# A change to a kernel

A Trainium2 kernel in raw Bass. Each change is traced through the code before it is run; then its result is given, and at the end why.

## The inputs

From the reference program:

~~~python
kernel_name = 'mk_gps_d1_gnn_r8_5b1157'
~~~

The reference program's inputs, by name, type and shape:

~~~text
x: float32 [1250, 768]
src: int32 [40000]
dst: int32 [40000]
edge_type_3: int32 [40000]
L0_gnn_W1: float32 [3, 768, 768]
L0_gnn_q1: float32 [768, 4]
L0_gnn_k1: float32 [768, 4]
L0_gnn_b1: float32 [768]
L0_gnn_W2: float32 [3, 768, 768]
L0_gnn_q2: float32 [768, 1]
L0_gnn_k2: float32 [768, 1]
L0_gnn_b2: float32 [768]
L0_mix_W_qkv: float32 [768, 2304]
L0_mix_b_qkv: float32 [2304]
L0_mix_W_out: float32 [768, 768]
L0_mix_b_out: float32 [768]
L0_ffn_weight_t: int8 [768, 768]
L0_ffn_bias: float32 [768]
~~~

## The kernel

This version passes the check below. Parts that the changes do not touch are left out, as marked.

~~~python
from contextlib import ExitStack
import concourse.bass as bass
from concourse import mybir
F32 = mybir.dt.float32
F16 = mybir.dt.float16
BF16 = mybir.dt.bfloat16
I32 = mybir.dt.int32
I8 = mybir.dt.int8
U16 = mybir.dt.uint16
ALU = mybir.AluOpType
ACT = mybir.ActivationFunctionType
AX = mybir.AxisListType
ds = bass.ds
P = 128
N = 1250
D = 768
E = 40000
R = 3
H = 4
HD = D // H
K6 = D // P
NB = -(-N // P)
NPAD = NB * P
TAIL = N - (NB - 1) * P
WD = 42
WK = WD * R
NW = -(-N // WD)
ND = NW * WD
DB = 3 * WD
NDB = ND // DB
DTAIL = N - (NDB - 1) * DB
ET = 125
# ... lines 33 to 41 left out
NRG = 4
RG = NPAD // NRG
BIG = -1e30
GW = 2 * DB
WN = 21
NWN = ND // WN
KN = WN * R
QN = NB * KN
QH = QN // 2
NTAB = 64
GN = GW // WN
NG = ND // GW
# ... lines 54 to 56 left out
PW = 25
# ... lines 58 to 60 left out
def build(nc, x, src, dst, et, W1, q1, k1, b1, W2, q2, k2, b2, Wqkv, bqkv, Wo, bo, wf, bf, W1t, W2t, out):
    ctx = ExitStack()
    with ctx:
        def sem(name):
            return ctx.enter_context(nc.semaphore(name))
        base = 16512
        used = [base]
# ... lines 68 to 74 left out
        def place(name, shape, dt, offset):
            return nc.alloc_sbuf_tensor_at(name, shape, dt, offset=base + KEEP + -(-offset // 32) * 32)
# ... lines 77 to 81 left out
        neg_w = keep("neg_w", [P, NWN], F32, 4)
        kcol = keep("kcol", [P, NB, R * H], F32, 4)
        kcol_leak = keep("kcol_leak", [P, NB, R * H], F32, 4)
        mkt = keep("mkt", [P, H, NW], F32, 4)
# ... lines 86 to 103 left out
        assert used[0] <= base + KEEP, used
# ... lines 105 to 114 left out
        ev_t = [place(f"ev_t{j}", [P, CW], F32, 166400 + 1536 * j) for j in range(2)]
        ev_m = [place(f"ev_m{j}", [P, CW], F32, 169600 + 1536 * j) for j in range(2)]
        yt_hi = place("yt_hi", [P, K6, NPAD], F16, 98304)
        yt_lo = place("yt_lo", [P, K6, NPAD], F16, 98304 + 15360)
        q_t = [place(f"q_t{j}", [P, RG], F32, 129024 + 1280 * j) for j in range(2)]
        q_m = [place(f"q_m{j}", [P, RG], F32, 131584 + 1280 * j) for j in range(2)]
        kvd = place("kvd", [P, K6, P], F32, 134144)
        spread = place("spread", [2 * K6, K6, P], F32, 137216)
        rden = place("rden", [2 * K6, NPAD], F32, 129024)
        rbc = [place(f"rbc{j}", [P, RG], F32, 140288 + 1280 * j) for j in range(2)]
        yv = [place(f"yv{j}", [P, RG], F32, 142848 + 1280 * j) for j in range(2)]
# ... lines 126 to 131 stand in the diff
        b2_bc0 = place("b2_bc0", [P, D], F32, 173056)
        oh_q = place("oh_q", [P, OHS, QN], F16, 190720)
        oh_p = place("oh_p", [P, OHS, P], F16, 200800)
        cb = [place(f"cb{j}", [P, QN], U16, 185344 + 1280 * j) for j in range(2)]
        cc_ = [place(f"cc{j}", [P, QN], U16, 145408 + 1280 * j) for j in range(2)]
        ev = [place(f"ev{j}", [P, CW], F32, 67584 + 1536 * j) for j in range(2)]
        ev2 = [place(f"ev2_{j}", [P, 2, CW], F16, 67584 + 1536 * j) for j in range(2)]
        hn = [place(f"hn{j}", [P, NDB, CW], F32, 72288 + 15360 * j) for j in range(2)]
        kq2 = place("kq2", [2 * R, NPAD], F32, 82944)
        CT = place("CT", [P, NWN, NB, R, WN], U16, 127008)
        assert 127008 + NWN * QN * 2 <= 202900
        mt = [place(f"mt{j}", [P, NB, WK], BF16, 70656 + 2528 * j) for j in range(2)]
        mb = [place(f"mb{j}", [P, ND], BF16, 86816 + 2560 * j) for j in range(2)]
        kbc = place("kbc", [P, H, ND], F32, 91936)
        tt_junk = [place(f"tt_junk{j}", [P, ND], BF16, 112096 + 2528 * j) for j in range(H // 2)]
# ... lines 147 to 151 left out
        tbc = place("tbc", [P, 3, 2, NTAB], F32, 108864)
        srow = place("srow", [NTAB, 2, NT], F32, 110400)
        wlo = place("wlo", [NTAB, 2], F32, 112960)
        tix = place("tix", [NTAB, 2, NT], F32, 112992)
        ovl = place("ovl", [NTAB, NT], F32, 115552)
        wrk = place("wrk", [NTAB, NT], F32, 116832)
        tab = place("tab", [NTAB, 8], F32, 118112)
        tabi = place("tabi", [NTAB, 4], I32, 118144)
        ltri = place("ltri", [NTAB, NTAB], F32, 118176)
        e_blk = place("e_blk", [P, 3, ET], F32, 118432)
# ... lines 162 to 168 stand in the diff
        mx = place("mx", [32, H, WD], F32, 113376)
        mx2 = place("mx2", [32, H, WD], F32, 114048)
        tq = place("tq", [32, 2, R * H, WD], F32, 114720)
        xrh = [place(f"xrh{j}", [P, R, NB, XH], F32, (72288, 0)[j]) for j in range(2)]
        qbc = [place(f"qbc{j}", [P, 2, ND], F32, 95456 + 10080 * j) for j in range(2)]
        vb = [place(f"vb{j}", [P, ND], F32, 23168 + 5056 * j) for j in range(2)]
        tb = [place(f"tb{j}", [P, ND], F32, 33280 + 5056 * j) for j in range(2)]
        pf = [place(f"pf{j}", [P, ND + 4], F32, 43392 + 5056 * j) for j in range(2)]
        he = place("he", [P, NDB, HD + 1], F32, 53760)
        he_z = place("he_z", [P, NDB, 1], F32, 123296)
# ... lines 179 to 190 left out
        kbc2 = place("kbc2", [P, ND], F32, 101568)
        mb2 = [place(f"mb2_{j}", [P, ND], BF16, 106624 + 2560 * j) for j in range(2)]
        tt_junk2 = [place(f"tt_junk2_{j}", [P, ND], BF16, 111744 + 2560 * j) for j in range(2)]
        qr2 = place("qr2", [32, R, WD], F32, 116864)
        mr2 = place("mr2", [32, 1, WK], F32, 117376)
        al_2 = place("al_2", [32, R, 1, WD], F32, 117888)
        al2_2 = place("al2_2", [32, R, 1, WD], F32, 118400)
        mx_2 = place("mx_2", [32, 1, WD], F32, 118912)
        mx2_2 = place("mx2_2", [32, 1, WD], F32, 119104)
        tq2 = place("tq2", [32, 2, R, WD], F32, 119296)
# ... lines 201 to 208 left out
        ps = ctx.enter_context(nc.psum_tensor("ps", [P, 8, 512], F32))
# ... lines 210 to 216 left out
        kq_d = scratch("kq_d", (2 * R * H, NPAD), F32)
        kq2_d = scratch("kq2_d", (2 * R, NPAD), F32)
        mb_d = scratch("mb_d", (NW, WK, ND), BF16)
        ct_d = scratch("ct_d", (P, NWN, QN), U16)
        tab_d = scratch("tab_d", (1, 4 * NTAB), I32)
        tq_d = scratch("tq_d", (2, R * H, ND), F32)
        tq2_d = scratch("tq2_d", (2, R, ND), F32)
        h_d = scratch("h_d", (ND, D), F32)
        y_d = scratch("y_d", (ND, D), F32)
# ... lines 226 to 246 left out
        g_free = sem("g_free")
# ... lines 248 to 261 left out
        y_v = sem("y_v")
# ... lines 263 to 265 left out
        acc_out = sem("acc_out")
# ... lines 267 to 272 left out
        kc_done = sem("kc_done")
        kc_free = sem("kc_free")
        kl_done = sem("kl_done")
        kr_done = sem("kr_done")
        kr_out = sem("kr_out")
        kq_st = sem("kq_st")
        e_in = sem("e_in")
        e_step = sem("e_step")
        e_const = sem("e_const")
        e_tr = sem("e_tr")
        e_row = sem("e_row")
# ... lines 284 to 290 stand in the diff
        oh_free = sem("oh_free")
        ct_cnt = sem("ct_cnt")
        ct_ev = sem("ct_ev")
        ct_out = [sem(f"ct_out{j}") for j in range(2)]
        ct_in = [sem(f"ct_in{j}") for j in range(2)]
        mt_done = sem("mt_done")
        mt_tr = sem("mt_tr")
        mb_done = sem("mb_done")
        mb_out = [sem(f"mb_out{j}") for j in range(2)]
        mk_step = sem("mk_step")
        qr_in = sem("qr_in")
        t_tr = sem("t_tr")
        t_step = sem("t_step")
        tq_st = sem("tq_st")
# ... lines 305 to 350 left out
        def weights_free(eng, c):
            if c < C_Q:
                eng.wait_ge(g_done, NB * (c + 1))
            elif c < C_O:
                eng.wait_ge(q_done, 3 * NRG * (c - C_Q + 1))
# ... lines 356 to 358 left out
        def w1_segments():
            out, p = [], 0
            while p < NW // 2:
                def chunk(w):
                    return 2 * w // NB if w < PW else None
                q = p + 1
                while q < NW // 2 and q not in (1, NW // 2 - 1) and (chunk(2 * q), chunk(2 * q + 1)) == (chunk(2 * p), chunk(2 * p + 1)):
# ... lines 366 to 369 left out
        def window(eng, w, with_tile0=True):
            tile0 = eng.value_load(tabrow[0:1, ds(4 * w, 1)], min_val=0, max_val=NP - 3) if with_tile0 else None
            count = eng.value_load(tabrow[0:1, ds(4 * w + 1, 1)], min_val=3, max_val=NP)
            first = eng.value_load(tabrow[0:1, ds(4 * w + 2, 1)], min_val=0, max_val=NWN * NP)
            return tile0, count, first
        W_K, W_V, W_Q, W_A = 0, 2 * (NB // 2), 6 * (NB // 2), 6 * (NB // 2) + 2 * K6 + 1
        def att_window(n):
            return W_A + n - n // 4 if n % 4 != 3 and W_A + n - n // 4 < NWN else None
# ... lines 378 to 380 left out
        def load_windows(sp, w0, w1, which):
            sp.dma_start(CT[:, w0:w1, :, :, :].rearrange("p w a r d -> p (w a r d)"),
                         ct_d[:, w0:w1, :].rearrange("p w n -> p (w n)")).then_inc(ct_in[which], 16)
        def splittable(p1):
            return min(2 * R, min(4 * p1, 2 * PW) // NB + 2)
        def store_xr(sp, m, i, j):
            r, h0 = m // 2, m % 2 * 2
            sp.dma_start(xr_d[h0:h0 + 2, r, ds(i, 1), :, :].rearrange("h o p n -> p (o h) n"),
                         ev[j][:, :].rearrange("p (h n) -> p h n", h=2)).then_inc(ev_out[j], 16)
# ... lines 390 to 396 left out
        def load_table(sp, i):
            sp.dma_start(qbc[i % 2][:, :, :], tq_d[:, i % R * H + i // R, :].unsqueeze(0).to_broadcast([P, 2, ND])).then_inc(qb_in[i % 2], 16)
# ... lines 399 to 401 left out
        def store_h(sp, h, parts=(0, 1)):
# ... lines 403 to 412 left out
        def load_q2(sp, g):
            sp.dma_start(qb2[g % 2][:, :, :, :].rearrange("p s r d -> p (s r) d"),
                         tq2_d[:, :, g * GW:(g + 1) * GW].rearrange("s r d -> (s r) d").unsqueeze(0).to_broadcast([P, 2 * R, GW])
# ... lines 416 to 424 left out
        def store_out(sp, b):
            rows = DB if b < NDB - 1 else DTAIL
            sp.wait_ge(f_out, 2 * b + 2)
            sp.dma_start(out[b * DB:b * DB + rows, :], fx[0:rows, b, :]).then_inc(fo_st, 16)
        block = ctx.enter_context(nc.Block())
        @block.sync
        def _(sp):
            for a, arr in enumerate((src, dst, et)):
                rows = arr.rearrange("(t e) -> t e", e=ET)
                sp.dma_start(e_int[:, 0:2, a, :], rows[0:2 * P, :].rearrange("(c p) e -> p c e", p=P)).then_inc(e_in, 16)
                sp.dma_start(e_int[0:NT - 2 * P, 2, a, :], rows[2 * P:NT, :]).then_inc(e_in, 16)
# ... lines 436 to 438 left out
            sp.dma_start(bk_bc[:, :], bqkv[D:3 * D].unsqueeze(0).to_broadcast([P, 2 * D])).then_inc(bias_in, 16)
            sp.dma_start(bq_col[:, :], bqkv[0:D].rearrange("(k p) -> p k", p=P), allow_slow_non_contiguous=True).then_inc(bias_in, 16)
            sp.dma_start(bsum[:, :], bo.unsqueeze(0).to_broadcast([P, D])).then_inc(bias_in, 16)
            sp.dma_start(b2_bc0[:, :], b2.unsqueeze(0).to_broadcast([P, D])).then_inc(bias_in, 16)
# ... lines 443 to 455 left out
            for c in range(2):
                if c == 1:
                    chunk_load(4)
                with sp.Fori(0, NB // 2) as ii:
                    store_window(sp, W_K + c * (NB // 2) + ii, cb, 0)
            for c in range(2):
                chunk_load(5 + c)
                with sp.Fori(0, NB // 2) as ii:
# ... lines 464 to 488 left out
            for n in range(K6 * NRG):
                if att_window(n) is not None:
                    store_window(sp, att_window(n), cc_, (att_window(n) - W_A) % 2)
                if n % 2 and WT_TILES // 2 + 9 + n // 2 < WT_TILES:
                    wq_load(WT_TILES // 2 + 9 + n // 2)
            sp.wait_ge(kr_out, NRG)
            sp.dma_start(kq_d[:, :], kq[:, :]).then_inc(kq_st, 16)
            for m in range(2):
                weights_load(sp, m)
            sp.wait_ge(kq_st, 16)
# ... lines 499 to 519 stand in the diff
            for p0, p1, chunk in w1_segments():
                with sp.Fori(p0, p1) as wi:
                    for jw in range(2):
                        w = 2 * wi + jw
                        sp.wait_ge(mb_done, w + 3)
                        sp.dma_start(mb_d[ds(w, 1), :, :].rearrange("o p n -> (o p) n"), mb[jw][0:WK, :]).then_inc(mb_out[jw], 16)
                        if chunk[jw] is not None:
                            for j in range(2):
                                sp.wait_ge(g_free, 6 * NB + 2 * w + j + 3)
                                store_xr(sp, chunk[jw], 2 * w + j - NB * chunk[jw], j)
# ... lines 530 to 552 stand in the diff
            for h in range(H):
                if h >= 2:
                    sp.wait_ge(mm_done, (h - 1) * R * NB + 2)
                loads = ((1,), (), (2,), (3,))[h]
                for r in range(R):
                    i = h * R + r
                    if i >= 2:
                        sp.wait_ge(x_done, (i - 1) * NB)
                        sp.wait_ge(y_exp, (i - 1) * NB)
                    if i >= 1:
                        load_table(sp, i)
# ... lines 564 to 578 left out
            sp.wait_ge(kr_out, 2 * NRG)
            sp.dma_start(kq2_d[:, :], kq2[:, :]).then_inc(kq2_st, 16)
            sp.wait_ge(kq2_st, 16)
            for u in range(2):
                for r in range(R):
                    sp.dma_start(kbc2[u * KN + r * WN:u * KN + (r + 1) * WN, :],
                                 kq2_d[R + r, 0:ND].unsqueeze(0).to_broadcast([WN, ND])).then_inc(k2_in, 16)
            sp.dma_start(qr2[0:NW, :, :], kq2_d[0:R, 0:ND].rearrange("a (w d) -> w a d", d=WD)).then_inc(q2_in, 16)
# ... lines 587 to 590 left out
            for m in range(2 * R):
# ... lines 592 to 597 left out
                with sp.Fori(0, NB // 2) as ii:
                    if M2_0 <= m < M2_0 + 3:
                        for jw in range(2):
                            w = 2 * (NB // 2 * (m - M2_0) + ii) + jw
                            sp.wait_ge(mk2_step, 2 * w + 1)
                            sp.dma_start(mb2[jw][0:WK, :], mb_d[ds(w, 1), :, :].rearrange("o p n -> (o p) n")).then_inc(mb_in[jw], 16)
                    for j in range(2):
                        sp.wait_ge(g_free, (12 + m) * NB + 2 * ii + j + 3)
                        store_x2(sp, m, 2 * ii + j, j)
                if m == 2 * R - 2:
                    sp.wait_ge(t_step, 28)
                    sp.dma_start(tq2_d.rearrange("s a (w d) -> w (s a) d", d=WD), tq2[0:NW, :, :, :].rearrange("w s a d -> w (s a) d")).then_inc(tq_st, 16)
                    sp.wait_ge(tq_st, 32)
# ... lines 611 to 633 left out
            sp.dma_start(bf_bc[:, :], bf.unsqueeze(0).to_broadcast([P, D])).then_inc(wf_in, 16)
# ... lines 635 to 638 left out
        def _(pool):
# ... lines 640 to 648 left out
            pool.affine_select(out=ident[:, :], in_=ident[:, :], compare_op=ALU.not_equal, fill=1.0, base=0,
                               pattern=[[-1, P]], channel_multiplier=1).then_inc(consts_done, 1)
            pool.wait_ge(consts_done, 3)
            pool.tensor_copy(ident16[:, :], ident[:, :]).then_inc(consts_done, 1)
            pool.iota(wlo[:, :], [[KN - 1, 2]], base=0, channel_multiplier=KN, allow_small_or_imprecise_dtypes=True)
            pool.iota(tix[:, 0, :].rearrange("p (t u) -> p t u", u=2), [[1, NP], [0, 2]], base=1, channel_multiplier=0, allow_small_or_imprecise_dtypes=True)
            pool.iota(tix[:, 1, :].rearrange("p (t u) -> p t u", u=2), [[1, NP], [0, 2]], base=1000, channel_multiplier=0, allow_small_or_imprecise_dtypes=True)
            pool.affine_select(out=ltri[:, :], in_=ones[0:NTAB, 0:NTAB], compare_op=ALU.is_gt, fill=0.0, base=0,
                               pattern=[[1, NTAB]], channel_multiplier=-1).then_inc(e_const, 1)
            pool.iota(patf[:, :].rearrange("p (a r d) -> p a r d", a=NB, r=R), [[A_STEP, NB], [1, R], [R, WN]], base=0, channel_multiplier=0,
                      allow_small_or_imprecise_dtypes=True)
            pool.iota(iota_l[:, :], [[1, P]], base=0, channel_multiplier=0, allow_small_or_imprecise_dtypes=True)
            pool.iota(neg_w[:, :], [[-KN, NWN]], base=0, channel_multiplier=0, allow_small_or_imprecise_dtypes=True)
# ... lines 662 to 667 left out
            def rstd_part(j, n, mean_var, out, rows=P):
                pool.wait_ge(mv_done, n + 1)
                pool.tensor_tensor(vare[0:rows, j, :], mean_var[0:rows, 1:2], cst[0:rows, 0:1], ALU.add).then_inc(vare_done, 1)
                pool.wait_ge(vare_done, n + 1)
                pool.tensor_tensor(out[0:rows, :], vare[0:rows, j, :], cst[0:rows, 1:2], ALU.pow).then_inc(rstd_done, 1)
            with pool.Fori(0, NB // 2) as ii:
# ... lines 674 to 681 left out
            with pool.Fori(0, NB) as i:
                pool.tensor_tensor(sub(X, i), sub(X, i), bsum[:, :], ALU.add).then_inc(xb_done, 1)
            w_lo_part(2)
            w_lo_part(3)
            w_lo_part(4)
            w_lo_part(5)
            w_lo_part(6)
            w_lo_part(7)
            for n in range(K6 * NRG):
                g, p6 = n // K6, n % K6
# ... lines 692 to 697 stand in the diff
                w_lo_part(C_X + m)
            pool.wait_ge(g_done, 12 * NB)
            for j in range(2):
                pool.memset(xrh[j][:, :, :, HD:HD + 1].rearrange("p r b o -> p (r b) o"), 1.0)
                pool.memset(pf[j][:, ND:ND + 4], 0.0).then_inc(one_done, 1)
            pool.wait_ge(mm_done, H * R * NB + 2)
            pool.memset(xt_hi[:, :, ND:NPAD], 0.0)
            pool.memset(xt_lo[:, :, ND:NPAD], 0.0).then_inc(pad_done, 1)
            pool.wait_ge(h_st, 32 * H)
            for m in range(2 * R):
                w_lo_part(C_2 + m)
            pool.wait_ge(tq_st, 32)
# ... lines 710 to 716 left out
            for g in range(NG):
                for r in range(R):
                    with pool.Fori(0, NB // 2) as ss:
# ... lines 720 to 734 left out
        def _(act):
            def w_hi_part(c):
# ... lines 737 to 739 left out
                act.activation(w_hi[c % 2][:, :, :], wst[c % 2][:, :, :], ACT.Copy).then_inc(w_hi_done, 1)
            w_hi_part(0)
            w_hi_part(1)
            with act.Fori(0, NB // 2) as ii:
                for j in range(2):
                    for hf in range(2):
                        n = 2 * (2 * ii + j) + hf
                        act.wait_ge(tr_done, n + 1)
                        act.activation(xt_hi[:, 3 * hf:3 * hf + 3, ds((2 * ii + j) * P, P)],
                                       ps[:, 2 * j + hf, 0:3 * P].rearrange("p (k n) -> p k n", k=3), ACT.Copy).then_inc(th_done, 1)
# ... lines 750 to 752 left out
            def window_out(w, bank, stage, u, stored):
                act.wait_ge(ct_cnt, w + 1)
                act.wait_ge(ct_out[u], 16 * stored + 16)
                act.activation(stage[u][:, :].rearrange("p (q n) -> p q n", q=2), ps[:, bank:bank + 2, 0:QH], ACT.Copy).then_inc(ct_ev, 1)
            for c in range(2):
                with act.Fori(0, NB // 2) as ii:
                    for j in range(2):
                        n = c * NB + 2 * ii + j
                        act.wait_ge(g_free, n + 3)
# ... lines 762 to 769 left out
            for c in range(2):
                with act.Fori(0, NB // 2) as ii:
# ... lines 772 to 775 left out
            for c in range(2):
                with act.Fori(0, 3) as fb:
                    window_out(W_Q + 2 * (3 * c + fb), 6, cc_, 0, 20 + 3 * c + fb)
                    for g in range(NRG):
                        n = (3 * c + fb) * NRG + g
# ... lines 781 to 787 left out
            def y_hi_part(n):
                g, p6 = n // K6, n % K6
                act.wait_ge(y_v, n + 1)
                act.activation(yt_hi[:, p6, g * RG:(g + 1) * RG], yv[n % 2][:, :], ACT.Copy).then_inc(y_hi, 1)
# ... lines 792 to 796 left out
            for n in range(K6 * NRG):
                att_out(n - 1)
                act.wait_ge(y_done, n + 1)
                if n >= 2:
                    act.wait_ge(y_v, n - 1)
                act.activation(rbc[n % 2][:, :], ps[:, 2 + n % 2, 0:RG], ACT.Copy).then_inc(rbc_done, 1)
                if n >= 1:
                    y_hi_part(n - 1)
            y_hi_part(K6 * NRG - 1)
            act.wait_ge(wt_used, WT_TILES)
            act.activation(wqk_hi[:, :, :], ps[:, 4, 0:K6 * 2 * R * H].rearrange("p (k n) -> p k n", k=K6), ACT.Copy).then_inc(wqk_step, 1)
            act.activation(wqk2_hi[:, :, :], ps[:, 5, 0:K6 * 2 * R].rearrange("p (k n) -> p k n", k=K6), ACT.Copy).then_inc(wqk_step, 1)
            for g in range(NRG):
                act.wait_ge(kr_done, g + 1)
                act.activation(kq[:, g * RG:(g + 1) * RG], ps[0:2 * R * H, g, 0:RG], ACT.Copy).then_inc(kr_out, 1)
            act.wait_ge(kc_free, 1)
            act.activation(kcol_leak[:, :, :], kcol[:, :, :], ACT.Copy, scale=0.2).then_inc(kl_done, 1)
            act.sem_inc(ev_out[0], 16)
            act.sem_inc(ev_out[1], 16)
            act.sem_inc(mb_out[0], 16)
            act.sem_inc(mb_out[1], 16)
            act.sem_inc(mb_done, 2)
# ... lines 819 to 827 stand in the diff
                act.activation(ev[j][:, :], ps[:, 6 + j, 0:CW], ACT.Copy).then_inc(g_free, 1)
            def mask(w, jw):
                act.wait_ge(mt_tr, w + 1)
                act.activation(mt[jw][:, :, :].rearrange("p a (u k) -> p u a k", u=2),
                               CT[:, ds(2 * w, 2), :, :, :].rearrange("p u a r d -> p u a (r d)"),
                               ACT.Relu, bias=cst[:, 3:4], scale=BIG).then_inc(mt_done, 1)
            split = 2
            mask(0, 0)
            for p0, p1, chunk in w1_segments():
                with act.Fori(p0, p1) as wi:
                    for jw in range(2):
                        w = 2 * wi + jw
                        after = p1 < NW // 2 or jw == 0
# ... lines 841 to 843 left out
                        act.activation(mb[jw][0:WK, :], psb[0:WK, 1024 * (4 - 2 * jw):1024 * (4 - 2 * jw) + ND], ACT.Copy).then_inc(mb_done, 1)
# ... lines 845 to 852 left out
            with act.Fori(PW, PW + NB // 2) as v:
# ... lines 854 to 867 left out
            def head_sums(h):
# ... lines 869 to 871 left out
                for b0, b1 in PARTS:
                    act.activation(he[0:DB, b0:b1, :].rearrange("p (a b) n -> p a (b n)", b=2), ps[0:DB, b0 // 2:b1 // 2, 0:2 * (HD + 1)],
                                   ACT.Copy).then_inc(he_done, 1)
# ... lines 875 to 884 left out
            for h in range(H):
                for r in range(R):
                    i = h * R + r
                    act.wait_ge(qb_in[i % 2], 16 * (i // 2 + 1))
                    if h >= 1 and r == 0:
                        pair(i, 0)
                        pair(i, 1, h - 1)
                        with act.Fori(2, NB // 2) as ss:
# ... lines 893 to 898 left out
                    else:
                        with act.Fori(0, NB // 2) as ss:
                            pair(i, ss)
            head_sums(H - 1)
            def ht_hi(hf):
                for b in range(NDB):
                    n = hf * NDB + b
                    act.wait_ge(tr_done, 2 * NB + n + 1)
                    act.activation(xt_hi[:, 3 * hf:3 * hf + 3, b * DB:(b + 1) * DB],
                                   ps[:, n % 4, 0:3 * DB].rearrange("p (k n) -> p k n", k=3), ACT.Copy).then_inc(th_done, 1)
# ... lines 909 to 913 left out
            for g in range(NRG):
                act.wait_ge(kr_done, NRG + g + 1)
                act.activation(kq2[:, g * RG:(g + 1) * RG], ps[0:2 * R, g, 0:RG], ACT.Copy).then_inc(kr_out, 1)
            act.wait_ge(kc_free, 2)
            act.activation(kcol_leak[:, :, 0:R], kcol[:, :, 0:R], ACT.Copy, scale=0.2).then_inc(kl_done, 1)
            w_hi_part(C_2 + 1)
            for m in range(2 * R):
                with act.Fori(0, NB // 2) as ii:
                    for j in range(2):
# ... lines 923 to 925 left out
                        act.activation(ev2[j][:, 1, :], ps[:, 6 + j, 0:CW], ACT.Copy).then_inc(xr_hi, 1)
                if m + 2 < 2 * R:
                    w_hi_part(C_2 + m + 2)
            def exponentials2(g, r, ss):
# ... lines 930 to 933 left out
                for j in range(2):
                    act.wait_ge(p_done, n + j + 3)
                    act.wait_ge(mm_done, n + j + 1)
                    act.activation(ph2[j][:, 0:GW], p2[j][:, :], ACT.Copy).then_inc(phi_done, 1)
# ... lines 938 to 940 left out
            for g in range(NG):
                for r in range(R):
                    if g < NG - 1 or r < 2:
                        with act.Fori(0, NB // 2) as ss:
                            exponentials2(g, r, ss)
                    else:
                        for ss in range(NB // 2):
                            exponentials2(g, r, ss)
                            if 1 <= ss <= 3:
                                act.wait_ge(wf_in, 32)
                                k2 = slice(2 * ss - 2, 2 * ss)
                                act.activation(wf16[:, k2, :], wf8[:, k2, :].bitcast(I8), ACT.Copy).then_inc(wf_done, 1)
                            for b in quantised_in(ss):
                                quantised(b)
            def transposed(b):
# ... lines 956 to 958 left out
                act.activation(fqt[b % 2][:, :, 0:DB], ps16[:, b % 2, 0:K6 * DB].rearrange("p (k n) -> p k n", k=K6), ACT.Copy).then_inc(f_cp, 1)
# ... lines 960 to 966 left out
        def _(dve):
            dve.sem_inc(tl_done, 4)
            dve.sem_inc(g_free, 2)
# ... lines 970 to 981 left out
            for c, rows in enumerate((P, P, rest)):
                for m, op in enumerate((ALU.min, ALU.max)):
                    last = dve.tensor_reduce(tmm[0:rows, c, m:m + 1], e_key[0:rows, c, :], AX.X, op)
# ... lines 985 to 987 left out
            for c, rows in enumerate((P, P, rest)):
                for m in range(2):
                    last = dve.tensor_scalar(tbc[0:rows, c, m, :], ones[0:rows, 0:NTAB], tmm[0:rows, c, m:m + 1], None, ALU.mult)
            last.then_inc(e_step, 1)
            edges = ((P, slice(0, 2)), (rest, slice(2, 3)))
            for rows, c in edges:
                last = dve.tensor_scalar(e_blk[0:rows, c, :], e_flt[0:rows, c, 0, :], 1.0 / P, -(P - 1) / (2.0 * P), ALU.mult, ALU.add)
            last.then_inc(blk_done, 1)
            dve.wait_ge(blk_done, 1)
            for rows, c in edges:
                last = dve.tensor_scalar(e_blk[0:rows, c, :], e_blk[0:rows, c, :], MAGIC, None, ALU.add)
            last.then_inc(blk_done, 1)
            dve.wait_ge(blk_done, 2)
            for rows, c in edges:
                last = dve.tensor_scalar(e_blk[0:rows, c, :], e_blk[0:rows, c, :], MAGIC, float(A_STEP), ALU.subtract, ALU.mult)
            last.then_inc(blk_done, 1)
            dve.wait_ge(blk_done, 3)
            for rows, c in edges:
                dve.tensor_tensor(e_code[0:rows, c, :], e_blk[0:rows, c, :], e_key[0:rows, c, :], ALU.add)
                last = dve.scalar_tensor_tensor(e_lo[0:rows, c, :], e_blk[0:rows, c, :], -float(P) / A_STEP, e_flt[0:rows, c, 0, :], ALU.mult, ALU.add)
# ... lines 1008 to 1038 left out
            def row_stats(src, j, n, mean_var, rows=P):
                for hf in range(2):
                    dve.bn_stats(stat[0:rows, j, hf, :], src[0:rows, hf * CW:(hf + 1) * CW]).then_inc(st_done, 1)
                dve.wait_ge(st_done, 2 * n + 2)
                dve.memset(tick[:, j:j + 1], 0.0)
                dve.bn_aggr(mean_var[0:rows, :], stat[0:rows, j, :, :].rearrange("p a b -> p (a b)")).then_inc(mv_done, 1)
# ... lines 1045 to 1049 left out
            with dve.Fori(0, NB // 2) as ii:
# ... lines 1051 to 1061 left out
            def one_hots(w, tile0, count, first):
                with dve.Fori(0, count) as jj:
# ... lines 1064 to 1078 left out
            for c in range(2):
                with dve.Fori(0, NB // 2) as ii:
                    for j in range(2):
# ... lines 1082 to 1084 left out
                        dve.tensor_tensor(ev_t[j][:, :], ps[:, 6 + j, 0:CW], bk_bc[:, c * CW:(c + 1) * CW], ALU.add).then_inc(g_free, 1)
# ... lines 1086 to 1092 left out
            for c in range(2):
                with dve.Fori(0, NB // 2) as ii:
                    for j in range(2):
# ... lines 1096 to 1098 left out
                        dve.tensor_tensor(sub(V, i)[:, 3 * c:3 * c + 3, 0:P], ps[:, 6 + j, 0:CW].rearrange("p (k n) -> p k n", k=3),
                                          bk_bc[:, D + c * CW:D + (c + 1) * CW].rearrange("p (k n) -> p k n", k=3), ALU.add).then_inc(g_free, 1)
# ... lines 1101 to 1104 left out
            dve.tensor_copy(spread[:, :, :].rearrange("p k (u n) -> p (k u) n", u=2),
                            ident[0:2 * K6, 0:2 * K6].unsqueeze(2).to_broadcast([2 * K6, 2 * K6, P // 2])).then_inc(kvd_done, 1)
# ... lines 1107 to 1117 left out
            for c in range(2):
                with dve.Fori(0, 3) as fb:
                    count_part(W_Q + 2 * (3 * c + fb) + 1)
                    for g in range(NRG):
                        n = (3 * c + fb) * NRG + g
# ... lines 1123 to 1125 left out
                        if g % 2:
                            for g2 in (g - 1, g):
                                n2 = (3 * c + fb) * NRG + g2
# ... lines 1129 to 1132 left out
            for g in range(NRG):
# ... lines 1134 to 1138 left out
            for g in range(NRG):
                if g == 0:
                    invert(0)
                if g + 1 < NRG:
# ... lines 1143 to 1145 left out
                for p6 in range(K6):
# ... lines 1147 to 1149 left out
                    dve.tensor_tensor(yv[n % 2][:, :], ps[:, n % 2, 0:RG], rbc[n % 2][:, :], ALU.mult).then_inc(y_v, 1)
                    if att_window(n) is not None and att_window(n) + 1 < NWN:
                        count_part(att_window(n) + 1)
            dve.wait_ge(wqk_step, 2)
            dve.tensor_tensor(wqk_lo[:, :, :], ps[:, 4, 0:K6 * 2 * R * H].rearrange("p (k n) -> p k n", k=K6), wqk_hi[:, :, :],
                              ALU.subtract).then_inc(wqk_step, 1)
            dve.tensor_tensor(wqk2_lo[:, :, :], ps[:, 5, 0:K6 * 2 * R].rearrange("p (k n) -> p k n", k=K6), wqk2_hi[:, :, :],
                              ALU.subtract).then_inc(wqk_step, 1)
            dve.wait_ge(kc_done, 1)
            dve.tensor_copy(kcol[:, :, :], ps[:, 4, 0:NB * 2 * R * H].rearrange("p (i n) -> p i n", i=NB)[:, :, R * H:2 * R * H]).then_inc(kc_free, 1)
            for c in range(2):
                with dve.Fori(0, NB // 2) as ii:
                    for j in range(2):
                        i = 2 * ii + j
                        dve.wait_ge(g_done, 4 * NB + c * NB + i + 1)
# ... lines 1165 to 1171 stand in the diff
                for h in range(H):
                    if h % 2 == 0:
                        if h:
                            dve.wait_ge(mk_step, 5 * w + 10 + h)
                        dve.memset(tick[:, jw:jw + 1], 0.0)
                    dve.tensor_tensor_reduce(out=tt_junk[h % 2][0:WK, :], in0=kbc[0:WK, h, :], in1=mb[jw][0:WK, :], scale=1.0, scalar=2 * BIG,
                                             op0=ALU.subtract, op1=ALU.max, accum_out=mk4[jw][0:WK, h:h + 1]).then_inc(mk_step, 1)
            def keep_maxima(w, jw):
                dve.wait_ge(mk_step, 5 * w + 14)
                dve.tensor_copy(mkt[0:WK, :, ds(w, 1)].rearrange("p h o -> p (h o)"), mk4[jw][0:WK, :]).then_inc(mk_step, 1)
            with dve.Fori(0, NW // 2) as wi:
# ... lines 1183 to 1185 left out
            def softmax_tables(t0, nh, tr_count, q_sem, q_count, mr, qr, al, al2, mx, mx2, tq):
                dve.wait_ge(t_tr, tr_count)
                dve.tensor_copy(mr[0:NW, :, :], ps[0:NW, 0, 0:nh * WK].rearrange("p (h k) -> p h k", h=nh)).then_inc(t_step, 1)
                dve.wait_ge(q_sem, q_count)
                dve.wait_ge(t_step, t0 + 1)
                qv = qr[0:NW, :, :].rearrange("p (r h) d -> p r h d", r=R)
                for r in range(R):
                    dve.tensor_tensor(al[0:NW, r, :, :].rearrange("p h (u d) -> p h u d", u=2),
                                      mr[0:NW, :, :].rearrange("p h (u r d) -> p h u r d", u=2, r=R)[:, :, :, r, :],
                                      qv[:, r, :, :].rearrange("p h (u d) -> p h u d", u=2), ALU.add).then_inc(t_step, 1)
                dve.wait_ge(t_step, t0 + 4)
                flat = al[0:NW, :, :, :].rearrange("p a b c -> p (a b c)")
                dve.scalar_tensor_tensor(al2[0:NW, :, :, :].rearrange("p a b c -> p (a b c)"), flat, 0.2, flat, ALU.mult, ALU.max).then_inc(t_step, 1)
                dve.wait_ge(t_step, t0 + 5)
                dve.tensor_tensor(mx[0:NW, :, :], al2[0:NW, 0, :, :], al2[0:NW, 1, :, :], ALU.max).then_inc(t_step, 1)
                dve.wait_ge(t_step, t0 + 6)
                dve.tensor_tensor(mx2[0:NW, :, :], mx[0:NW, :, :], al2[0:NW, 2, :, :], ALU.max).then_inc(t_step, 1)
                dve.wait_ge(t_step, t0 + 7)
                dve.scalar_tensor_tensor(mx[0:NW, :, :], mx2[0:NW, :, :], 1e-2 * BIG, mx2[0:NW, :, :], ALU.is_gt, ALU.mult).then_inc(t_step, 1)
                dve.wait_ge(t_step, t0 + 8)
                tv = tq[0:NW, :, :, :].rearrange("p s (r h) d -> p s r h d", r=R)
                for r in range(R):
                    dve.tensor_tensor(tv[:, 0, r, :, :], qv[:, r, :, :], mx[0:NW, :, :], ALU.subtract).then_inc(t_step, 1)
                    dve.scalar_tensor_tensor(tv[:, 1, r, :, :], qv[:, r, :, :], 0.2, mx[0:NW, :, :], ALU.mult, ALU.subtract).then_inc(t_step, 1)
            softmax_tables(0, H, 1, qr_in, 16, mr, qr, al, al2, mx, mx2, tq)
# ... lines 1211 to 1215 left out
            def head_z(h):
                if h == 0:
                    dve.wait_ge(b1_in, 16)
                for q, (b0, b_end) in enumerate(PARTS):
# ... lines 1220 to 1230 left out
            def head_out(h):
                for q, (b0, b1) in enumerate(PARTS):
                    dve.wait_ge(hx_step, 6 * h + 3 * q + 3)
                    dve.scalar_tensor_tensor(he_m[0:DB, b0:b1, :], he_e[0:DB, b0:b1, :], -1.0, he[0:DB, b0:b1, 0:HD], ALU.add, ALU.add).then_inc(hf_done, 1)
            for h in range(H):
                for r in range(R):
                    i = h * R + r
                    with dve.Fori(0, NB // 2) as ss:
# ... lines 1239 to 1244 left out
                        for j in range(2):
                            dve.wait_ge(v_step, n + j + 3)
                            dve.wait_ge(mm_done, n + j + 1)
                            dve.scalar_tensor_tensor(pf[j][:, 0:ND].rearrange("p (w d) -> p w d", d=WN), vb[j][:, :].rearrange("p (w d) -> p w d", d=WN), 2.0,
# ... lines 1249 to 1268 left out
            for m in range(2 * R):
                if m == M2_0:
                    dve.wait_ge(k2_in, 96)
                with dve.Fori(0, NB // 2) as ii:
                    for j in range(2):
                        dve.wait_ge(xr_hi, m * NB + 2 * ii + j + 1)
                        dve.tensor_tensor(ev2[j][:, 0, :], ps[:, 6 + j, 0:CW], ev2[j][:, 1, :], ALU.subtract).then_inc(g_free, 1)
                    if M2_0 <= m < M2_0 + 3:
                        for jw in range(2):
# ... lines 1278 to 1281 left out
                            dve.tensor_tensor_reduce(out=tt_junk2[jw][0:WK, :], in0=kbc2[0:WK, :], in1=mb2[jw][0:WK, :], scale=1.0, scalar=2 * BIG,
                                                     op0=ALU.subtract, op1=ALU.max, accum_out=mk2[jw][0:WK, :]).then_inc(mk2_step, 1)
                            dve.wait_ge(mk2_step, 2 * w + 5)
                            dve.tensor_copy(mkt[0:WK, 0, ds(w, 1)], mk2[jw][0:WK, :]).then_inc(mk2_step, 1)
# ... lines 1286 to 1303 left out
            def weights_part(g, r, ss):
# ... lines 1305 to 1312 left out
                for j in range(2):
                    dve.wait_ge(x_done, n + j + 1)
                    dve.wait_ge(plo_done, n - U2 + j + 1)
                    dve.scalar_tensor_tensor(p2[j][:, :].rearrange("p (w d) -> p w d", d=WN), v2[j][:, :].rearrange("p (w d) -> p w d", d=WN), 2.0,
# ... lines 1317 to 1328 left out
            for g in range(NG):
                dve.wait_ge(q2b_in[g % 2], 16 * (g // 2 + 1))
                for r in range(R):
                    if g < NG - 1 or r == 0:
                        with dve.Fori(0, NB // 2) as ss:
# ... lines 1334 to 1365 left out
        def _(pe):
# ... lines 1367 to 1369 left out
            for c, rows in enumerate((P, P, NT - 2 * P)):
                o = slice(c * P, c * P + rows)
                pe.transpose(ps[0:ET, 4, o], e_code[0:rows, c, :], ident[0:rows, 0:rows])
                pe.transpose(ps[0:ET, 5, o], e_lo[0:rows, c, :], ident[0:rows, 0:rows])
                for m in range(2):
                    last = pe.transpose(ps[0:NTAB, 6 + m, o], tbc[0:rows, c, m, :], ident[0:rows, 0:rows])
# ... lines 1376 to 1379 left out
            with pe.Fori(0, NB // 2) as ii:
# ... lines 1381 to 1397 left out
            def count_window(w, bank, count, first):
# ... lines 1399 to 1411 left out
                with pe.Fori(1, count - 1) as jj:
# ... lines 1413 to 1415 left out
            for c in range(4):
                pe.wait_ge(w_lo_done, c + 1)
                with pe.Fori(0, NB // 2) as ii:
                    for j in range(2):
# ... lines 1420 to 1424 left out
                        pe.wait_ge(g_free, n + 1)
# ... lines 1426 to 1429 left out
            pe.wait_ge(g_free, 4 * NB + 2)
            for p6 in range(K6):
                o = p6 % 3 * (P + 1)
                for b in range(NB):
                    rows = P if b < NB - 1 else TAIL
                    last = pe.matmul(ps[:, 4 + p6 // 3, o:o + P + 1], KF[0:rows, b, p6 * P:(p6 + 1) * P], V[0:rows, b, p6, :],
# ... lines 1436 to 1452 left out
            for c in range(2):
                cc = C_Q + c
                pe.wait_ge(w_lo_done, cc + 1)
                for fb in range(3):
                    wa = W_Q + 2 * (3 * c + fb)
                    of_wa, of_wb = window(pe, wa, False)[1:], window(pe, wa + 1, False)[1:]
                    for k in range(K6):
# ... lines 1460 to 1462 left out
                        for step, (w, t) in enumerate(((w_h, xt_hi), (w_h, xt_lo), (w_l, xt_hi))):
                            for g in range(NRG):
                                n = (3 * c + fb) * NRG + g
# ... lines 1466 to 1481 left out
            pe.wait_ge(q_out, 2 * 3 * NRG + 2)
            for g in range(NRG):
# ... lines 1484 to 1488 left out
            for n in range(K6 * NRG):
                g, p6 = n // K6, n % K6
                if p6 == 0:
                    pe.wait_ge(r_step, NRG + g + 1)
                if n >= 2:
                    pe.wait_ge(y_v, n - 1)
# ... lines 1495 to 1510 left out
            def node_rows(hi, lo, n):
                for g in range(NRG):
                    for k in range(K6):
                        for step, (w, t) in enumerate(((hi, xt_hi), (hi, xt_lo), (lo, xt_hi))):
# ... lines 1515 to 1519 left out
            pe.wait_ge(y_v, K6 * NRG)
            node_rows(wqk_hi, wqk_lo, 2 * R * H)
            pe.wait_ge(y_lo, K6 * NRG + 2)
            pe.wait_ge(ct_ev, NWN + 1)
            for c in range(2):
                cc = C_O + c
                pe.wait_ge(w_lo_done, cc + 1)
                with pe.Fori(0, NB // 2) as ii:
                    for j in range(2):
                        pe.wait_ge(g_free, 4 * NB + c * NB + 2 * ii + j + 1)
                        product(cc, yt_hi, yt_lo, 2 * ii + j, 6 + j).then_inc(g_done, 1)
            def mask_rows(w, jw):
                pe.wait_ge(mt_done, w + 1)
                pe.wait_ge(mb_done, w + 1)
                for a in range(NB):
                    n = min(P, ND - a * P)
                    o = 1024 * (4 - 2 * jw) + a * P
                    last = pe.transpose(psb[0:WK, o:o + n], mt[jw][0:n, a, :], identb[0:n, 0:n])
# ... lines 1538 to 1543 stand in the diff
                    if c is not None:
                        pe.wait_ge(w_lo_done, C_X + c + 1)
                with pe.Fori(p0, p1) as wi:
                    for jw in range(2):
                        w = 2 * wi + jw
                        after = p1 < NW // 2 or jw == 0
                        if chunk[jw] is not None:
                            for j in range(2):
                                pe.wait_ge(g_free, 6 * NB + 2 * w + j + 1)
                                product(C_X + chunk[jw], xt_hi, xt_lo, 2 * w + j - NB * chunk[jw], 6 + j).then_inc(g_done, 1)
                        if after:
                            mask_rows(w + 1, 1 - jw)
            def last_products(v0, v1):
                with pe.Fori(v0, v1) as v:
                    for j in range(2):
# ... lines 1559 to 1570 stand in the diff
                out = [ps[:, b // 2, b % 2 * (HD + 1):(b % 2 + 1) * (HD + 1)] for b in range(NDB)]
                pe.wait_ge(p_done, n + 3)
                for b in range(NDB):
                    mm = pe.matmul(out[b], pf[j][:, b * DB:b * DB + P], x, start=(first and b % 2 == 0), stop=False, skip_group_check=True)
                mm.then_inc(mm_done, 1)
            for h in range(H):
                pe.wait_ge(xrh_in[h % 2], 16 * (h // 2 + 1))
                if h >= 1:
                    pe.wait_ge(he_done, 2 * h)
                for r in range(R):
                    for s in range(2 if r == 0 else 0):
                        unit_products((h * R + r) * NB + s, h, r, s, s, s == 0)
                    with pe.Fori(1 if r == 0 else 0, NB // 2) as ss:
# ... lines 1584 to 1600 left out
            for m in range(2 * R):
                cc = C_2 + m
                pe.wait_ge(w_lo_done, cc + 1)
                with pe.Fori(0, NB // 2) as ii:
                    for j in range(2):
                        pe.wait_ge(g_free, 12 * NB + m * NB + 2 * ii + j + 1)
                        product(cc, xt_hi, xt_lo, 2 * ii + j, 6 + j).then_inc(g_done, 1)
                if m == 2 * R - 2:
                    pe.wait_ge(mk2_step, 2 * NW + 4)
                    pe.wait_ge(kr_out, 2 * NRG)
                    pe.transpose(ps[0:NW, 0, 0:WK], mkt[0:WK, 0, :], ident[0:WK, 0:WK]).then_inc(t_tr, 1)
            pe.wait_ge(one_done, 4)
            pe.wait_ge(t_step, 16)
            def unit_products2(g, r, s, j, first):
                rows = x2[r]
                def cols(a, b):
                    return rows[:, ds(s, 1), a:b].rearrange("p o n -> p (o n)")
# ... lines 1618 to 1625 left out
            for g in range(NG):
                if g >= 2:
                    pe.wait_ge(o_step, 8 * (g - 1))
                if g == 1:
                    pe.wait_ge(g_free, 18 * NB + 2)
                for r in range(R):
# ... lines 1632 to 1639 left out
                    with pe.Fori(1 if r == 0 else 0, NB // 2) as ss:
# ... lines 1641 to 1691 left out
~~~

## The check

Each version is built for the chip and then run in the instruction-level simulator with its race detector on. The run must end, and the outputs must be finite and agree with the reference within bounds. A version can fail by a data race, a semaphore race, a deadlock, NaN or inf, wrong values, a read of memory that it has not written, or a refusal by the build. The simulator fills memory that was never written with NaN and refuses most reads of bytes that still belong to an earlier tile. The race detector takes semaphore waits and drains, with what follows from them, as order. Queue order serves between TensorE's matmuls and transposes, except in the row-tile case below; on another engine it does not order a compute instruction's write after an earlier compute instruction's read, whatever the distance. It also counts as data races, when nothing orders them, two engines on one PSUM bank and 32-partition quadrant, reads included; two matmuls from different row tiles of one tiling mode into one bank and quadrant; and two Pool instructions in which different Q7 cores both read or both write the same 16 partitions, the cores being counted from each operand's start partition. A wait on an engine's compute instruction covers its earlier compute instructions. Most reads of SBUF or PSUM bytes last written under another tensor's name are refused, padding included.

## Change 1, to the kernel above

~~~diff
--- before.py
+++ after.py
@@ -126,6 +126,7 @@
         wt = [place(f"wt{j}", [P, D], F32, 148480 + 3072 * j) for j in range(3)]
         qkn = place("qkn", [P, K6, 2, H], F32, 157696)
         qkn2 = place("qkn2", [P, K6, 2], F32, 157888)
+        sel = place("sel", [2 * R * H, H, 2, R, WN], F32, 134144)
         kq = place("kq", [2 * R * H, NPAD], F32, 129024)
         bk_bc = place("bk_bc", [P, 2 * D], F32, 176128)
         bsum = place("bsum", [P, D], F32, 182272)
@@ -162,7 +163,7 @@
         e_code = place("e_code", [P, 3, ET], F32, 119936)
         e_lo = place("e_lo", [P, 3, ET], F32, 121440)
         patf = place("patf", [P, QN], F32, 122944)
-        qr = place("qr", [32, R * H, WD], F32, 105312)
+        qr = place("qr", [32, R * H, WD], F32, 119200)
         mr = place("mr", [32, H, WK], F32, 107328)
         al = place("al", [32, R, H, WD], F32, 109344)
         al2 = place("al2", [32, R, H, WD], F32, 111360)
@@ -284,7 +285,9 @@
         e_base = sem("e_base")
         tab_st = sem("tab_st")
         tab_in = sem("tab_in")
-        kbc_in = sem("kbc_in")
+        sel_done = sem("sel_done")
+        kb_mm = sem("kb_mm")
+        kb_done = sem("kb_done")
         blk_done = sem("blk_done")
         pat_done = sem("pat_done")
         oh_rdy = sem("oh_rdy")
@@ -499,21 +502,18 @@
             sp.wait_ge(y_lo, K6 * NRG + 2)
             sp.wait_ge(ct_out[0], 16 * 36 + 16)
             sp.wait_ge(ct_out[1], 16 * 24 + 16)
-            for w0 in range(2, NWN, 10):
-                load_windows(sp, w0, min(w0 + 10, NWN), 1)
+            for w0 in range(8, NWN, 13):
+                load_windows(sp, w0, w0 + 13, 1)
             for c in range(2):
                 with sp.Fori(0, NB // 2) as ii:
                     for j in range(2):
                         i = 2 * ii + j
                         sp.wait_ge(g_free, 4 * NB + c * NB + i + 3)
                         sp.dma_start(acc_d[ds(i * P, P), c * CW:(c + 1) * CW], sub(X, i)[:, c * CW:(c + 1) * CW]).then_inc(acc_out, 16)
+            sp.wait_ge(kb_mm, H)
             load_windows(sp, 0, 2, 0)
-            sp.wait_ge(acc_out, 16 * 2 * NB)
-            sp.wait_ge(kl_done, 1)
-            for u in range(2):
-                for r in range(R):
-                    rows = kq_d[R * H + r * H:R * H + (r + 1) * H, 0:ND]
-                    sp.dma_start(kbc[u * KN + r * WN:u * KN + (r + 1) * WN, :, :], rows.unsqueeze(0).to_broadcast([WN, H, ND])).then_inc(kbc_in, 16)
+            load_windows(sp, 2, 8, 1)
+            sp.dma_start(qr[0:NW, :, :], kq_d[0:R * H, 0:ND].rearrange("a (w d) -> w a d", d=WD)).then_inc(qr_in, 16)
             loaded = 4
             for m in range(2, loaded):
                 weights_load(sp, m)
@@ -530,23 +530,24 @@
                 for m in range(loaded, min(2 * R, splittable(p1) + 2)):
                     weights_load(sp, m)
                 loaded = min(2 * R, splittable(p1) + 2)
+            def last_stores(v0, v1):
+                with sp.Fori(v0, v1) as v:
+                    for j in range(2):
+                        sp.wait_ge(g_free, 6 * NB + 2 * v + j + 3)
+                        store_xr(sp, 2 * R - 1, 2 * v + j - NB * (2 * R - 1), j)
+            last_stores(PW, PW + 2)
             for j in range(2):
                 sp.wait_ge(ev_out[j], 16 * PW + 16)
                 sp.wait_ge(mb_out[j], 16 * NW // 2 + 16)
             sp.wait_ge(mk_step, 5 * NW + 10)
             sp.wait_ge(mt_tr, NW + 2)
-            sp.dma_start(qr[0:NW, :, :], kq_d[0:R * H, 0:ND].rearrange("a (w d) -> w a d", d=WD)).then_inc(qr_in, 16)
             load_head(sp, 0)
             sp.wait_ge(t_step, 14)
             sp.dma_start(tq_d.rearrange("s a (w d) -> w (s a) d", d=WD), tq[0:NW, :, :, :].rearrange("w s a d -> w (s a) d")).then_inc(tq_st, 16)
-            for v0, v1 in ((PW, PW + 2), (PW + 2, PW + NB // 2)):
-                with sp.Fori(v0, v1) as v:
-                    for j in range(2):
-                        sp.wait_ge(g_free, 6 * NB + 2 * v + j + 3)
-                        store_xr(sp, 2 * R - 1, 2 * v + j - NB * (2 * R - 1), j)
-                if v0 == PW:
-                    sp.wait_ge(tq_st, 16)
-                    load_table(sp, 0)
+            last_stores(PW + 2, PW + 3)
+            sp.wait_ge(tq_st, 16)
+            load_table(sp, 0)
+            last_stores(PW + 3, PW + NB // 2)
             for j in range(2):
                 sp.wait_ge(ev_out[j], 16 * (PW + NB // 2) + 16)
             sp.dma_start(b1_bc[:, :], b1.unsqueeze(0).to_broadcast([P, D])).then_inc(b1_in, 16)
@@ -692,6 +693,14 @@
                 pool.wait_ge(y_hi, n + 1)
                 pool.tensor_tensor(yt_lo[:, p6, g * RG:(g + 1) * RG], yv[n % 2][:, :], yt_hi[:, p6, g * RG:(g + 1) * RG],
                                    ALU.subtract).then_inc(y_lo, 1)
+            pool.wait_ge(y_v, K6 * NRG)
+            pool.memset(sel[:, :, :, :, :], 0.0).then_inc(sel_done, 1)
+            pool.wait_ge(sel_done, 1)
+            for h in range(H):
+                for u in range(2):
+                    last = pool.affine_select(out=sel[:, h, u, :, :], in_=sel[:, h, u, :, :], compare_op=ALU.not_equal, fill=1.0, base=-(R * H + h),
+                                              pattern=[[-H, R], [0, WN]], channel_multiplier=1)
+            last.then_inc(sel_done, 1)
             w_lo_part(C_X)
             w_lo_part(C_X + 1)
             for m in range(2, 2 * R):
@@ -819,9 +828,13 @@
             act.sem_inc(mt_tr, 2)
             w_hi_part(C_X)
             w_hi_part(C_X + 1)
-            act.wait_ge(acc_out, 16 * 2 * NB)
+            for n, h in enumerate(range(H - 1, -1, -1)):
+                act.wait_ge(kb_mm, n + 1)
+                if n == 2:
+                    act.wait_ge(acc_out, 16 * 2 * NB)
+                act.activation(kbc[0:WK, h, :].rearrange("p (q n) -> p q n", q=3), ps[0:WK, 3 * (n % 2):3 * (n % 2) + 3, 0:ND // 3], ACT.Copy).then_inc(kb_done, 1)
             act.wait_ge(ct_in[0], 16)
-            act.wait_ge(ct_in[1], 16 * 6)
+            act.wait_ge(ct_in[1], 16 * 5)
             def xr_part(n, k, j):
                 act.wait_ge(ev_out[j], 16 * k + 16)
                 act.wait_ge(g_done, 6 * NB + n + 1)
@@ -1165,7 +1178,7 @@
                         dve.tensor_tensor(sub(X, i)[:, c * CW:(c + 1) * CW], ps[:, 6 + j, 0:CW], sub(X, i)[:, c * CW:(c + 1) * CW],
                                           ALU.add).then_inc(g_free, 1)
             dve.sem_inc(mk_step, 10)
-            dve.wait_ge(kbc_in, 96)
+            dve.wait_ge(kb_done, H)
             def maxima(w, jw):
                 dve.wait_ge(mb_done, w + 3)
                 dve.wait_ge(mk_step, 5 * w + 10)
@@ -1538,6 +1551,15 @@
                 last.then_inc(mt_tr, 1)
             pe.wait_ge(kc_free, 1)
             pe.wait_ge(kr_out, NRG)
+            pe.wait_ge(sel_done, 2)
+            for n, h in enumerate(range(H - 1, -1, -1)):
+                if n >= 2:
+                    pe.wait_ge(kb_done, n - 1)
+                for q in range(3):
+                    last = pe.matmul(ps[0:WK, 3 * (n % 2) + q, 0:ND // 3], sel[:, h, :, :, :].rearrange("p u r d -> p (u r d)"),
+                                     kq[:, q * ND // 3:(q + 1) * ND // 3], start=True, stop=True)
+                last.then_inc(kb_mm, 1)
+            pe.wait_ge(kb_done, H)
             mask_rows(0, 0)
             for p0, p1, chunk in w1_segments():
                 for c in chunk:
@@ -1559,12 +1581,12 @@
                         pe.wait_ge(g_free, 6 * NB + 2 * v + j + 1)
                         product(C_X + 2 * R - 1, xt_hi, xt_lo, 2 * v + j - NB * (2 * R - 1), 6 + j).then_inc(g_done, 1)
             pe.wait_ge(w_lo_done, C_X + 2 * R)
-            last_products(PW, PW + 1)
+            last_products(PW, PW + 2)
             pe.wait_ge(mk_step, 5 * NW + 10)
             for h in range(H):
                 last = pe.transpose(ps[0:NW, 0, h * WK:(h + 1) * WK], mkt[0:WK, h, :], ident[0:WK, 0:WK])
             last.then_inc(t_tr, 1)
-            last_products(PW + 1, PW + NB // 2)
+            last_products(PW + 2, PW + NB // 2)
             pe.wait_ge(one_done, 2)
             def unit_products(n, h, r, s, j, first):
                 x = xrh[h % 2][:, r, :, :][:, ds(s, 1), :].rearrange("p o n -> p (o n)")
~~~

### Trace

1. Hunks, in order.
   - New SBUF `sel`, 24 partitions, 4·2·3·21·4 = 2016 bytes at 134144.
   - `qr` moves from 105312 to 119200.
   - `kbc_in` goes; `sel_done`, `kb_mm`, `kb_done` arrive.
   - SP: the CT loads are split 8..60 by 13, then 0..2 and 2..8 after `kb_mm`. The `kbc` DMAs and SP's `acc_out` and `kl_done` waits go; the `qr` load moves up.
   - SP tail: `last_stores` in three pieces, the first ahead of the head load.
   - Pool builds `sel`.
   - ACT copies PSUM to `kbc`; its `ct_in[1]` wait becomes 80.
   - DVE waits `kb_done`.
   - PE: 12 selector matmuls in banks 0-5; `last_products` split at PW+2.

2. Values of `sel`. The affine value at partition p, relation r is p-(12+h)-4r. `not_equal` keeps the 0.0 and fills 1.0 where it is zero, at p = 12+4r+h. For h=0 these are 12, 16, 20; for h=3 they are 15, 19, 23, all below 24. Output row u·63+r·21+d is therefore `kq` row R*H+r*H+h, the same row the removed DMA broadcast from `kq_d`. Columns `q*ND//3` are 0, 420, 840, ending at 1260. Each output is 420 fp32, inside one 512-word bank. Both operands are fp32 in SBUF from partition 0, and the output is fp32 PSUM: legal. The old DMA and `qr` load between them read all 24 rows over 0:ND, so no new `kq` column enters a zero product.

3. Lifetime of `sel`, 134144..136160. `kq` and `q_m` end at 134144 and `spread` begins at 137216; the printed older occupant is `kvd`. Could PE still read `kvd` when Pool clears it? Pool waits `y_v` 24, and each `y_v` comes from DVE's multiply of the attention product in PSUM, so the last product is finished. Pool waits `sel_done` 1 between memset and selects. The selects write disjoint columns, each in place on the same partitions, so no Q7 core reads another's. The last one gives 2, which PE awaits. Closed.

4. CT overlap. One window is 10·3·21·2 = 1260 bytes from 127008. `kq` (129024..134144) covers windows 1 to 5; `sel` covers 5 to 7. Window 8 begins at 137088, past `sel`'s end at 136160. The early loads run 8-21, 21-34, 34-47, 47-60, four of them, ending exactly at NWN. They touch the end of `kvd`, `spread`, `rbc`, `yv`; SP has waited `y_lo` 26, which follows the attention products. Windows 0..8 overwrite the end of `yt_lo`, `kq` and `sel`, and are issued after `sp.wait_ge(kb_mm, H)`. PE's matmuls complete in program order, as the Trainium skill's TensorE page says, so that wait covers C_O's reads of `yt_lo` and the selector reads. SP itself waited `kq_st` for the DMA's read of `kq`. Count: 4+1 loads, 80 = `16 * 5`. All windows arrive before `mask(0, 0)`.

5. PSUM. n=0 uses banks 0-2, n=1 banks 3-5, n=2 0-2, n=3 3-5. Earlier tenants: `kq` rows in banks 0-3, read by ACT under `kr_out`; `wqk` in 4 and 5, read by ACT before `kr_out`, and by DVE before the `kcol` copy that gives `kc_free`; `kcol` in bank 4, under `kc_free`. PE waits both semaphores. n=2 waits `kb_done` 1, n=3 waits 2. The following `pe.wait_ge(kb_done, H)` precedes the mask transposes, which use banks 4-5 or 2-3. DVE's C_O reads and later products stay in 6 and 7. No bank is shared at once.

6. `kbc` bytes: h=0 91936, h=1 96976, h=2 102016, h=3 107056, end 112096. ACT goes 3, 2, 1, 0. `yt_hi` starts at 98304, and its PE reads end before `kb_mm` 1. Which heads touch X? X's own placement is not printed. Ten fp32 rows of 768 take 30720 bytes, and 67584+30720 = 98304 fits both `ev` at 67584 and `yt_hi`. On that reading only h=1 and h=0 touch X, exactly those behind the `acc_out` 320 wait. All 20 stores have then landed, so mixed DMA increments cannot satisfy it early. Later `mt`, `mb` and `ev` writes follow it on ACT. DVE's `tt_junk` over old `yt` bytes follows `kb_done`, hence PE's reads.

7. `qr`: 32-partition tile, 2016 bytes, 119200..121216. It lies inside `yt_lo` (113664..129024) and over dead `e_blk`/`e_code`. The load follows `kb_mm` 4, hence the C_O products. `tt_junk` ends at 117152 and `tq` at 118752; it no longer touches `kbc`, so loading it before the maxima is sound. Lines 147-151, which may place tiles near there, are left out. DVE reads `qr` after `qr_in` 16, filled by a single DMA.

8. Cycle? SP waits `kb_mm` 4: PE n=3 needs `kb_done` 2, which precedes ACT's `acc_out` wait. ACT's `acc_out` needs SP's X stores, issued before SP's `kb_mm` wait and driven by DVE's `g_free`. `sel_done` needs only `y_v`. No cycle. The removed SP wait on `acc_out` is replaced through ACT: `mb_done` follows it, and SP awaits `mb_done` before any head load. `kbc` no longer reads DRAM.

9. Tail. PE runs v=25, 26 before the `mkt` transposes. v=26, j=0 needs `g_free` 113, ACT's copy of v=25, j=0. ACT needs `ev_out` 416 for v=25 and 432 for v=26; SP stores 25 and 26 before it waits for `mk_step` or `t_step`. PE then waits `mk_step` 160, which DVE reaches from `mb_done` alone. v=27 is stored before the `tq_st` wait, 28 and 29 after `load_table`. Three pieces cover 25..29 once each.

10. Does the late `ev_out` 16·25+16 wait admit a mixture? The store of v=25 is issued after ACT had already seen 416 for that buffer, and 26 after 432. The threshold was met before later increments existed. `load_head(0)` needs heads 0 chunks (m = 0, 2, 4), all stored before v=25; m=5 is heads 2 and 3. ACT lines 845-867 are left out, so its tail is judged by its printed loop bounds.

11. Forecast. The riskiest access is the DMA of CT windows 2..8 over `kq` and `sel`; `sp.wait_ge(kb_mm, H)` closes it. Next is `kbc` over X, closed by `acc_out` before n=2. No fault is found; the remaining doubt is in unprinted placements near 119200 and ACT's unprinted tail. A pass is expected.

Verdict before the run: it passes the check (chance of passing: 86 in 100).

### Result

The version passed the check. It also gave the right result on a Trainium2 chip.

## Why change 1 passed

A near version failed with a data race:

~~~text
RaceCondition: Single-core race (core 0)
WRITE(tq_163) without proper synchronization with prior op READ(qr_157) which is DVE instruction #1522, but this WRITE is only synchronized with DVE instructions through #1520.
Prior Instruction I-8298 : DVE TensorScalarPtr out=[dt.float32@tq_163_set+504:[[1008, 30], [1, 168]]] in=[dt.float32@qr_157_set:[[504, 30], [1, 168]], 0.2, dt.float32@mx_161_set:[[168, 30], [1, 168]]] op0=AluOpType.mult reverse0=False op1=AluOpType.subtract reverse1=False apply_transpose=False is_tensor_scalar_addr=False is_scalar_tensor_tensor=True is_tensor_tensor_scan=False negate_second_output=False  update:S[t_step]++1
[cut]
~~~

From that version to this one:

~~~diff
--- before.py
+++ after.py
@@ -164,5 +164,5 @@
         e_lo = place("e_lo", [P, 3, ET], F32, 121440)
         patf = place("patf", [P, QN], F32, 122944)
-        qr = place("qr", [32, R * H, WD], F32, 117184)
+        qr = place("qr", [32, R * H, WD], F32, 119200)
         mr = place("mr", [32, H, WK], F32, 107328)
         al = place("al", [32, R, H, WD], F32, 109344)
~~~

The easiest break is where `qr` is put. The change loads it before the maxima, so it can no longer sit at 105312 inside `kbc` (91936..112096). It must also stay clear of `tt_junk` and of the `softmax_tables` tiles.

`tq` holds 2·12·42·4 = 4032 bytes, 114720..118752. `place("qr", [32, R * H, WD], F32, 119200)` starts 448 bytes past that end.

The near version put `qr` at 117184..119200, which shares 1568 bytes with `tq`. In the last loop of `softmax_tables`, each DVE statement reads `qr` and writes `tq`, with no wait between the statements. The message's prior read, I-8298, takes `qr` relation 0 (117184..117856) and writes the `tq` slab at +504 elements. The racing write is likely the same statement for r=1, at 117408..118080; the message does not print its line.

The deciding rule is the check's: queue order on an engine other than TensorE does not order a compute instruction's write after an earlier compute instruction's read. The message shows it: the write is synchronized with DVE only through #1520, while the read is #1522. At 119200 the two tiles share no byte, so the unwaited loop is harmless.

Early loading is otherwise kept safe by `sp.wait_ge(kb_mm, H)`, which puts the load after the PE reads of `yt_lo`.

The trace in hindsight. The forecast was right. Step 7 decides it: it gives `tq`'s end, 118752, below `qr`'s start, 119200. It does not, however, say that the unwaited DVE loop makes this gap necessary; the trace ranked the CT windows over `kq` and `sel`, then `kbc` over X, as the riskiest instead.

Step 7 is false in "`tt_junk` ends at 117152": 112096 + 2528 + 1260·2 = 117144 (117152 only if padded to 32 bytes).

Step 6 guessed X's placement, step 7 left lines 147-151 open, and step 10 judged ACT's tail by its printed bounds. The pass settles these doubts for the simulator, and the chip run gave the right result.

To carry over. When a scratch tile is moved so that it can be loaded earlier, check its byte range against every tile that its reader's engine writes in the same unwaited loop, not only against the tiles it was moved away from.
